# A change to a kernel

A Trainium2 kernel in Tile for eight cores. Each change is traced through the code before it is run; then its result is given, and at the end why.

## The inputs

From the reference program:

~~~python
kernel_name = 'mk_vit_tower_d1_tok_img1024_r4_b16b6e'
~~~

The reference program's inputs, by name, type and shape, before any split over the cores:

~~~text
x: bfloat16 [32, 3, 224, 224]
L0_tok_W: bfloat16 [256, 588]
L0_tok_b: bfloat16 [256]
L0_attn_wq: bfloat16 [256, 256]
L0_attn_wk: bfloat16 [256, 64]
L0_attn_wv: bfloat16 [256, 64]
L0_attn_wo: bfloat16 [256, 256]
L0_ffn_clip_x: bfloat16 [1]
L0_ffn_clip_down: bfloat16 [1]
L0_ffn_w_gate: bfloat16 [704, 256]
L0_ffn_w_up: bfloat16 [704, 256]
L0_ffn_w_down: bfloat16 [256, 704]
~~~

## The kernel

This version passes the check below. Lines that stand in the diff are not repeated here, as marked.

~~~python
import numpy as np
import concourse.bass as bass
from concourse import mybir
from concourse.libnrt import PhysicalAddress, get_dma_mask_from_physical, logical_to_physical_core_id
BF = mybir.dt.bfloat16
F16 = mybir.dt.float16
F32 = mybir.dt.float32
I16 = mybir.dt.int16
ALU = mybir.AluOpType
ACTF = mybir.ActivationFunctionType
X = mybir.AxisListType.X
POOL = mybir.EngineType.Pool
SP = mybir.EngineType.SP
NB = 4
NI = 704
NIC = 6
def input_shard_spec():
    return {"x": (("core_a", "core_b", "hbm"), None, None, None)}
def _tables():
    half = 8
    inv_freq = 1.0 / 10000.0 ** (np.arange(half, dtype=np.float32) / half)
    ang = np.arange(256, dtype=np.float32)[:, None] * inv_freq[None, :].astype(np.float32)
    cos, sin = np.cos(ang), np.sin(ang)
# ... lines 24 to 59 stand in the diff
        wkv_n = ct([128, 2, 128], BF, "wkv_n")
        wo_s = ct([128, 2, 256], BF, "wo_s")
        wqx = ct([128, 2, 512], BF, "wqx")
        wkx = ct([128, 2, 2, 128], BF, "wkx")
        gu_n = ct([128, 2, NIC, 256], BF, "gu_n")
# ... lines 65 to 284 stand in the diff
                ptf = pO.tile([1, 128], F32, name="po")
                T.transpose(ptf[:], red[:], identf[:])
                loc = cp.tile([1, 1], F32, name="loc" + nm)
                V.tensor_reduce(loc[:], ptf[:], X, ALU.max)
                every = cp.tile([1, 8, 1], F32, name="every" + nm)
                with tc.collective(replica_groups=groups, shared_outs=[every[:]], sems=1) as cc:
                    (recv,) = cc.sems
                    inc = cc.remote_dma_broadcast_einops(every[:], loc[:], remote_sem=recv, repeat="R p f -> S p R f")
                    cc.wait_inc(recv, inc, acquire=[every[:]])
                pb = pO.tile([128, 8], F32, name="po")
                T.matmul(pb[:], ones1[:], every[:].rearrange("p r f -> p (r f)"), start=True, stop=True)
                gm = wp.tile([128, 1], F32, name="gm" + nm)
                V.tensor_reduce(gm[:], pb[:], X, ALU.max)
                s = cp.tile([128, 1], F32, name="s" + nm)
                inv = cp.tile([128, 1], F32, name="inv" + nm)
# ... lines 300 to 306 stand in the diff
                    sl = slice(512 * tq, 512 * tq + 512)
                    V.tensor_scalar(q16[:], x2T[:, k, sl], inv1[:], 127.0, ALU.mult, ALU.min)
                    V.tensor_scalar(x2q[:, k, sl], q16[:], -128.0, None, ALU.max)
            sc1 = cp.tile([128, 2, NIC], F32, name="sc1")
            V.tensor_scalar(sc1[:], wsc[:], s1[:], None, ALU.mult)
        hr = cp.tile([128, NIC, 1024], BF, name="hr")
        mx2 = cp.tile([128, NIC], F32, name="mx2")
        hq = cp.tile([128, NIC, 1024], BF, name="hq")
        with tc.psum_pool(name="ps_g", bufs=2) as pg, tc.psum_pool(name="ps_u", bufs=2) as pu, tc.sbuf_pool(name="work2", bufs=2) as w2:
            for c in range(NIC):
                g_ = pg.tile([128, 1024], F32, name="g_")
                u_ = pu.tile([128, 1024], F32, name="u_")
                for (ps, w) in ((g_, wgT), (u_, wuT)):
                    for k in range(2):
                        for tq in range(2):
                            sl = slice(512 * tq, 512 * tq + 512)
                            T.matmul(ps[:, sl], w[:, k, 128 * c:128 * c + 128], x2q[:, k, sl], start=(k == 0), stop=(k == 1))
# ... lines 324 to 330 stand in the diff
            for b in range(NB):
                q16 = wp.tile([128, NIC, 256], I16, name="q16b")
                sl = slice(256 * b, 256 * b + 256)
                V.tensor_scalar(q16[:], hr[:, :, sl], inv2[:], 127.0, ALU.mult, ALU.min)
                V.tensor_scalar(hq[:, :, sl], q16[:], -128.0, None, ALU.max)
                pdt = pd.tile([128, 2, 256], F32, name="pdt")
                for t in range(2):
                    for c in range(NIC):
                        T.matmul(pdt[:, t, :], hq[:, c, 256 * b + 128 * t:256 * b + 128 * t + 128], wdT[:, c, :], start=(c == 0), stop=(c == NIC - 1))
                V.scalar_tensor_tensor(o_s[:, b].rearrange("p t d -> p (t d)"), pdt[:].rearrange("p t d -> p (t d)"), s2[:], h1_s[:, b].rearrange("p t d -> p (t d)"), ALU.mult, ALU.add)
            every = cp.tile([128, 8, NB, 512], BF, name="everyo")
            oview = out[:, :, :].rearrange("(r b) (t p) d -> r p b t d", r=8, p=128)
            with tc.collective(replica_groups=groups, shared_outs=[every[:]], sems=4, stream="gather") as cc:
                for arm in tc.SwitchCoreId([POOL, SP], n=128):
                    r = arm.logical % 8
                    base = arm.logical - r
                    dphys = logical_to_physical_core_id(base, arm.node_id_4, trn_type="TRN2")
                    dst = PhysicalAddress.from_phys(dphys, node_id=arm.node_id_4)
                    if r == 0:
                        cc.wait_entry_barrier(synchronizes=[every[:]])
                        tot = 0
                        for rr in range(1, 8):
                            s_ = logical_to_physical_core_id(base + rr, arm.node_id_4, trn_type="TRN2")
                            tot += bin(get_dma_mask_from_physical(s_, dphys)).count("1")
                        for b in range(NB):
                            nc.sync.dma_start(oview[0, :, b], o_s[:, b])
                        for b in range(NB):
                            cc.wait_inc(cc.sems[b], tot, acquire=[every[:, :, b, :]])
                            for t in range(2):
                                nc.sync.dma_start(out[:, :, :].rearrange("(r b) (t p) d -> b t p r d", r=8, p=128)[b, t][:, 1:8], every[:, 1:8, b, 256 * t:256 * t + 256])
                    else:
                        mask_ = get_dma_mask_from_physical(arm.pa.phys, dphys)
                        for b in range(NB):
                            cc.remote_dma(every[:, r, b, :], o_s[:, b].rearrange("p t d -> p (t d)"), remote_sem=cc.sems[b], pid=dst.pnc, routing_id=dst.rid, dma_engine_mask=mask_)
~~~

## The check

Each version is built for the chip and then run in the instruction-level simulator with its race detector on. The run must end, and the outputs must be finite and agree with the reference within bounds. A version can fail by a data race, a semaphore race, a deadlock, NaN or inf, wrong values, a read of memory that it has not written, or a refusal by the build. The simulator fills memory that was never written with NaN and refuses most reads of bytes that still belong to an earlier tile. Tile gives a tile its slot at its first write; tiles of one tag take their slots in the order in which the code first writes them, while other ready work may be reordered; a deadlock over slots is found when the kernel is built.

## Change 1, to the kernel above

~~~diff
--- before.py
+++ after.py
@@ -24,36 +24,39 @@
     p = np.arange(128)
     d = p % 8
     r = p % 32
-    cq = np.where((r < 16)[:, None], cos[:, d].T, sin[:, d].T)
-    tab = np.concatenate([cq, cos[:, d].T, sin[:, d].T], axis=1).astype(np.float16)
+    sgn = np.where(p % 16 < 8, -1.0, 1.0)[:, None]
+    ssin = sgn * sin[:, d].T
+    cq = np.where((r < 16)[:, None], cos[:, d].T, ssin)
+    tab = np.concatenate([cq, cos[:, d].T, ssin], axis=1).astype(np.float16)
     ident = np.eye(128, dtype=np.float32)
     t = np.arange(128)
     tri = np.where(t[:, None] > t[None, :], -1e30, 0.0).astype(np.float32)
-    mask = np.concatenate([tri, tri], axis=1)
+    full = np.full((128, 128), -1e30, np.float32)
+    zero = np.zeros((128, 128), np.float32)
+    mask = np.concatenate([tri, tri, tri.T, full, zero, tri.T], axis=1)
     return tab, ident, mask
 def kernel(tc, ins, outs):
+    import ml_dtypes
     nc = tc.nc
     out = outs[0]
     groups = [list(range(8))]
     V, S, G, T = nc.vector, nc.scalar, nc.gpsimd, nc.tensor
     tab_np, ident_np, mask_np = _tables()
     tab_d = nc.inline_tensor(tab_np, name="ropetab")
-    import ml_dtypes
     identb_d = nc.inline_tensor(ident_np.astype(ml_dtypes.bfloat16), name="identb")
     ident16_d = nc.inline_tensor(ident_np.astype(np.float16), name="ident16")
     identf_d = nc.inline_tensor(ident_np, name="identf")
     mask_d = nc.inline_tensor(mask_np.astype(ml_dtypes.bfloat16), name="maskb")
     ones_d = nc.inline_tensor(np.ones((1, 7168), dtype=ml_dtypes.bfloat16), name="onesrow")
-    S.preload_act_table_set("natural_log_exp_and_others")
     with tc.sbuf_pool(name="const", bufs=1) as cp:
         def ct(shape, dt, name):
             return cp.tile(shape, dt, name=name)
         identb = ct([128, 128], BF, "identb_s")
         ident16 = ct([128, 128], F16, "ident16_s")
         identf = ct([128, 128], F32, "identf_s")
-        mask = ct([128, 256], BF, "mask_s")
+        mask = ct([128, 768], BF, "mask_s")
         tab = ct([128, 768], F16, "tab_s")
-        wt_n = ct([128, 1176 + 320], BF, "wt_n")
+        wt_n = ct([128, 2, 896], BF, "wt_n")
         x_s = ct([128, NB, 8, 224], BF, "x_s")
         wT = ct([128, 14, 256], BF, "wT")
         wq_n = ct([128, 2, 256], BF, "wq_n")
@@ -65,220 +68,311 @@
         d_n = ct([128, 2, NI], BF, "d_n")
         clip = ct([128, 2], BF, "clip_s")
         sig = ct([128, 2], F32, "sig")
+        eps = ct([128, 1], F32, "eps_s")
         wgT = ct([128, 2, 768], BF, "wgT")
         wuT = ct([128, 2, 768], BF, "wuT")
         wdT = ct([128, NIC, 256], BF, "wdT")
         wsc = ct([128, 2, NIC], F32, "wsc")
         wds = ct([128, 2], F32, "wds")
+        am = ct([128, 2, NIC], F32, "am")
+        iw = ct([128, 2, NIC], F32, "iw")
+        amd = ct([128, 2], F32, "amd")
+        iwd = ct([128, 2], F32, "iwd")
+        guq = ct([128, 2, NIC, 256], BF, "guq")
+        gu16 = ct([128, 2, NIC, 256], I16, "gu16")
+        dq = ct([128, 2, 768], BF, "dq")
+        d16 = ct([128, 2, 704], I16, "d16")
         h_s = ct([128, NB, 2, 256], F32, "h_s")
         h1_s = ct([128, NB, 2, 256], F32, "h1_s")
         x2T = ct([128, 2, 1024], F16, "x2T")
         x2q = ct([128, 2, 1024], BF, "x2q")
-        mx1 = ct([128, 8], F32, "mx1")
+        mx1 = ct([128, NB], F32, "mx1")
+        recs = ct([128, NB, 2, 2, 8], F32, "recs")
         ones1 = ct([1, 128], F32, "ones1")
-        nc.sync.dma_start(wt_n[:, 0:1176].rearrange("p (c k) -> p c k", c=2), ins["L0_tok_W"][:, :].rearrange("(c p) k -> p c k", p=128))
+        onesc = ct([128, 1], F32, "onesc")
+        vas = [ct([128, 2, 4, 17], F16, f"va{i}") for i in range(2)]
+        def load_x(eng, b, hf):
+            for c in range(3):
+                eng.dma_start(
+                    x_s[64 * hf + 14 * c:64 * hf + 14 * c + 14, b, :, :],
+                    ins["x"][b, c, 112 * hf:112 * hf + 112, :].rearrange("(g i) w -> i g w", i=14))
+        V.memset(wt_n[:, :, 588:896], 0.0)
+        nc.sync.dma_start(wt_n[:, :, 0:588], ins["L0_tok_W"][:, :].rearrange("(c p) k -> p c k", p=128))
         nc.scalar.dma_start(identb[:], identb_d[:])
-        V.memset(wt_n[:, 1176:1496], 0.0)
-        V.memset(wT[:].bitcast(mybir.dt.uint32), 0)
-        V.memset(ones1[:], 1.0)
-        for b in range(NB):
-            for hf in range(2):
-                eng = nc.sync if hf == 0 else nc.scalar
-                for c in range(3):
-                    eng.dma_start(
-                        x_s[64 * hf + 14 * c:64 * hf + 14 * c + 14, b, :, :],
-                        ins["x"][b, c, 112 * hf:112 * hf + 112, :].rearrange("(g i) w -> i g w", i=14))
+        nc.gpsimd.dma_start(wt_n[:, :, 588:589], ins["L0_tok_b"][:].rearrange("(c p) -> p c", p=128).unsqueeze(2))
         for hf in range(2):
             nc.gpsimd.dma_start(x_s[64 * hf + 42:64 * hf + 43, :, :, :].rearrange("p a b c -> p (a b c)"), ones_d[:, :])
+        load_x(nc.sync, 0, 0)
+        load_x(nc.scalar, 0, 1)
+        S.preload_act_table_set("natural_log_exp_and_others")
         nc.gpsimd.dma_start(wq_n[:], ins["L0_attn_wq"][:, :].rearrange("(c p) k -> p c k", p=128))
         nc.gpsimd.dma_start(wkv_n[:, :, 0:64], ins["L0_attn_wk"][:, :].rearrange("(c p) k -> p c k", p=128))
         nc.gpsimd.dma_start(wkv_n[:, :, 64:128], ins["L0_attn_wv"][:, :].rearrange("(c p) k -> p c k", p=128))
+        nc.gpsimd.dma_start(ident16[:], ident16_d[:])
         nc.gpsimd.dma_start(tab[:], tab_d[:])
         nc.gpsimd.dma_start(mask[:], mask_d[:])
+        for b in range(1, NB):
+            for hf in range(2):
+                load_x(nc.sync, b, hf)
         nc.sync.dma_start(wo_s[:], ins["L0_attn_wo"][:, :].rearrange("(c p) k -> p c k", p=128))
         for k, nm in enumerate(["L0_ffn_w_gate", "L0_ffn_w_up"]):
             nc.sync.dma_start(gu_n[:, k, 0:5, :], ins[nm][0:640, :].rearrange("(c p) k -> p c k", p=128))
             nc.sync.dma_start(gu_n[0:64, k, 5, :], ins[nm][640:704, :])
         nc.sync.dma_start(d_n[:], ins["L0_ffn_w_down"][:, :].rearrange("(c p) k -> p c k", p=128))
-        nc.gpsimd.dma_start(ident16[:], ident16_d[:])
-        nc.gpsimd.dma_start(identf[:], identf_d[:])
-        nc.gpsimd.dma_start(clip[:, 0:1], ins["L0_ffn_clip_x"][:].unsqueeze(0).broadcast_to([128, 1]))
-        nc.gpsimd.dma_start(clip[:, 1:2], ins["L0_ffn_clip_down"][:].unsqueeze(0).broadcast_to([128, 1]))
-        wq5 = wq_n[:].rearrange("p c (h t d) -> p c h t d", h=16, t=2)
-        wx5 = wqx[:].rearrange("p c (h u t d) -> p c h u t d", h=16, u=2, t=2)
-        wk5 = wkv_n[:, :, 0:64].rearrange("p c (h t d) -> p c h t d", h=4, t=2)
-        wkx6 = wkx[:].rearrange("p c n (h u t d) -> p c n h u t d", h=4, u=2, t=2)
-        for c in range(2):
-            G.tensor_copy(wx5[:, c, :, 0], wq5[:, c])
-            G.tensor_copy(wx5[:, c, :, 1, 1], wq5[:, c, :, 0])
-            G.tensor_scalar(wx5[:, c, :, 1, 0], wq5[:, c, :, 1], -1.0, 0.0, ALU.mult, ALU.add)
-            for u in range(2):
-                G.tensor_copy(wkx6[:, c, 0, :, u], wk5[:, c])
-                G.tensor_copy(wkx6[:, c, 1, :, u, 1], wk5[:, c, :, 0])
-                G.tensor_scalar(wkx6[:, c, 1, :, u, 0], wk5[:, c, :, 1], -1.0, 0.0, ALU.mult, ALU.add)
-        with tc.psum_pool(name="ps_w", bufs=2) as pw:
-            for grp in range(4):
-                js = range(grp * 4, min(14, grp * 4 + 4))
-                pt = pw.tile([128, 4, 256], BF, name="pwt")
-                for jj, j in enumerate(js):
+        nc.sync.dma_start(identf[:], identf_d[:])
+        nc.sync.dma_start(clip[:, 0:1], ins["L0_ffn_clip_x"][:].unsqueeze(0).broadcast_to([128, 1]))
+        nc.sync.dma_start(clip[:, 1:2], ins["L0_ffn_clip_down"][:].unsqueeze(0).broadcast_to([128, 1]))
+        G.memset(eps[:], 1e-5)
+        G.memset(ones1[:], 1.0)
+        G.memset(onesc[:], 1.0)
+        for va in vas:
+            G.memset(va[:, :, :, 16:17], 1.0)
+        G.memset(guq[64:128, :, 5, :], 0.0)
+        G.memset(wsc[64:128, :, 5:6], 0.0)
+        G.memset(dq[:, :, 704:768], 0.0)
+        ENG = {mybir.EngineType.PE, mybir.EngineType.Activation, mybir.EngineType.DVE, POOL}
+        pm_ = tc.psum_pool(name="ps_mm", bufs=2)
+        pS_ = tc.psum_pool(name="ps_s", bufs=2)
+        pO_ = tc.psum_pool(name="ps_o", bufs=2)
+        wp_ = tc.sbuf_pool(name="work", bufs=2)
+        with pm_ as pm, pS_ as pS, pO_ as pO, wp_ as wp, tc.manual_schedule(engines=ENG):
+            for grp in range(2):
+                n = 8 if grp == 0 else 6
+                pt = pS.tile([128, 8, 256], BF, name="ps")
+                for jj in range(n):
+                    j = 8 * grp + jj
                     for ec in range(2):
-                        for hf in range(2):
-                            src = wt_n[:, 588 * ec + j:588 * ec + j + 14 * 42].rearrange("p (m s) -> p m s", s=14)[:, :, 0]
-                            T.transpose(pt[64 * hf:64 * hf + 42, jj, 128 * ec:128 * ec + 128], src, identb[:])
-                n = len(js)
-                for hf in range(2):
-                    eng = V.tensor_copy if hf == 0 else S.copy
-                    eng(wT[64 * hf:64 * hf + 42, grp * 4:grp * 4 + n, :], pt[64 * hf:64 * hf + 42, 0:n, :])
-            for hf in range(2):
-                nc.sync.dma_start(wT[64 * hf + 42:64 * hf + 43, 0, :], ins["L0_tok_b"][:].unsqueeze(0))
-        _es = []
-        ps_mm = tc.psum_pool(name="ps_mm", bufs=2)
-        ps_s = tc.psum_pool(name="ps_s", bufs=2)
-        ps_o = tc.psum_pool(name="ps_o", bufs=1)
-        ps_t = tc.psum_pool(name="ps_t", bufs=1)
-        wk_pool = tc.sbuf_pool(name="work", bufs=2)
-        with ps_mm as pm, ps_s as pS, ps_o as pO, ps_t as pT, wk_pool as wp:
-            def layernorm(src, dst, dt):
+                        s_ = wt_n[:, ec, :].rearrange("p (m s) -> p m s", s=14)[:, :, j].unsqueeze(1).broadcast_to([128, 2, 64])
+                        T.transpose(pt[:, jj, 128 * ec:128 * ec + 128], s_, identb[:])
+                V.tensor_copy(wT[:, 8 * grp:8 * grp + 4, :], pt[:, 0:4, :])
+                S.copy(wT[:, 8 * grp + 4:8 * grp + n, :], pt[:, 4:n, :])
+            wq5 = wq_n[:].rearrange("p c (h t d) -> p c h t d", h=16, t=2)
+            wx5 = wqx[:].rearrange("p c (h u t d) -> p c h u t d", h=16, u=2, t=2)
+            wk5 = wkv_n[:, :, 0:64].rearrange("p c (h t d) -> p c h t d", h=4, t=2)
+            wkx6 = wkx[:].rearrange("p c n (h u t d) -> p c n h u t d", h=4, u=2, t=2)
+            for c in range(2):
+                G.tensor_copy(wx5[:, c, :, 0], wq5[:, c])
+                G.tensor_copy(wx5[:, c, :, 1, 1], wq5[:, c, :, 0])
+                G.tensor_copy(wx5[:, c, :, 1, 0], wq5[:, c, :, 1])
+            for c in range(2):
+                for u in range(2):
+                    V.tensor_copy(wkx6[:, c, 0, :, u], wk5[:, c])
+                    V.tensor_copy(wkx6[:, c, 1, :, u, 1], wk5[:, c, :, 0])
+                    V.tensor_copy(wkx6[:, c, 1, :, u, 0], wk5[:, c, :, 1])
+            def ln_stats(src, wp):
                 st = wp.tile([128, 2, 6], F32, name="st")
                 mv = wp.tile([128, 2, 2], F32, name="mv")
+                for t in range(2):
+                    V.bn_stats(st[:, t, :], src[:, t, :])
+                for t in range(2):
+                    V.bn_aggr(mv[:, t, :], st[:, t, :])
+                return mv
+            def ln_norm(src, dst, mv, wp, eng):
                 rs = wp.tile([128, 2], F32, name="rs")
-                for t in range(2):
-                    V.bn_stats(st[:, t, :], src[:, t, :])
-                    V.bn_aggr(mv[:, t, :], st[:, t, :])
-                V.tensor_scalar(rs[:], mv[:, :, 1], 1e-5, None, ALU.add)
-                S.activation(rs[:], rs[:], ACTF.Ln)
+                S.activation(rs[:], mv[:, :, 1], ACTF.Ln, bias=eps[:])
                 S.activation(rs[:], rs[:], ACTF.Exp, scale=-0.5)
                 for t in range(2):
-                    V.tensor_scalar(dst[:, t, :], src[:, t, :], mv[:, t, 0:1], rs[:, t:t + 1], ALU.subtract, ALU.mult)
-            for b in range(NB):
-                ph = [pm.tile([128, 512], F32, name="mm") for _ in range(2)]
-                for j in range(14):
+                    eng.tensor_scalar(dst[:, t, :], src[:, t, :], mv[:, t, 0:1], rs[:, t:t + 1], ALU.subtract, ALU.mult)
+            def transpose4(dst, src, pm):
+                pt = pm.tile([128, 2, 256], F16, name="mm")
+                for t in range(2):
+                    for k in range(2):
+                        T.transpose(pt[:, k, 128 * t:128 * t + 128], src[:, t, 128 * k:128 * k + 128], ident16[:])
+                V.tensor_copy(dst, pt[:])
+            def qkv_q(cc, xT, qx, pm):
+                pq = pm.tile([128, 512], F32, name="mm")
+                for u in range(2):
+                    for k in range(2):
+                        T.matmul(pq[:, 256 * u:256 * u + 256], wqx[:, k, 128 * (2 * cc + u):128 * (2 * cc + u) + 128], xT[:, k, :], start=(k == 0), stop=(k == 1))
+                V.tensor_tensor(qx[:, 2 * cc:2 * cc + 2, :], pq[:].rearrange("p (u s) -> p u s", u=2), tab[:, 0:256].unsqueeze(1).broadcast_to([128, 2, 256]), ALU.mult)
+            def qkv_kv(xT, kr, va, pm, wp):
+                pk = pm.tile([128, 512], F32, name="mm")
+                for u in range(2):
+                    for k in range(2):
+                        T.matmul(pk[:, 256 * u:256 * u + 256], wkx[:, k, u, :], xT[:, k, :], start=(k == 0), stop=(k == 1))
+                ktmp = wp.tile([128, 512], F16, name="ktmp")
+                V.tensor_tensor(ktmp[:], pk[:], tab[:, 256:768], ALU.mult)
+                V.tensor_tensor(kr[:], ktmp[:, 0:256], ktmp[:, 256:512], ALU.add)
+                pv = pm.tile([128, 512], F32, name="mm")
+                for t in range(2):
+                    for k in range(2):
+                        T.matmul(pv[:, 64 * t:64 * t + 64], xT[:, k, 128 * t:128 * t + 128], wkv_n[:, k, 64:128], start=(k == 0), stop=(k == 1))
+                V.tensor_copy(va[:, :, :, 0:16], pv[:, 0:128].rearrange("p (t g d) -> p t g d", t=2, g=4))
+            D = [dict() for _ in range(NB)]
+            def tok(b, js):
+                d = D[b]
+                if "ph" not in d:
+                    d["ph"] = [pm.tile([128, 512], F32, name="mm") for _ in range(2)]
+                for j in js:
                     K = 43 if j == 0 else 42
                     for hf in range(2):
                         lhsT = x_s[64 * hf:64 * hf + K, b, :, :].rearrange("p g (x j) -> p g x j", j=14)[:, :, :, j]
-                        T.matmul(ph[hf][:, 0:256], lhsT, wT[64 * hf:64 * hf + K, j, :], start=(j == 0), stop=(j == 13))
-                for hf in range(2):
-                    S.copy(h_s[:, b, hf, :], ph[hf][:, 0:256])
-                xn = wp.tile([128, 2, 256], F16, name="xn")
-                layernorm(h_s[:, b], xn, BF)
-                xT = wp.tile([128, 2, 256], F16, name="xT")
-                pt = pT.tile([128, 2, 256], F16, name="pt")
-                for t in range(2):
-                    for k in range(2):
-                        T.transpose(pt[:, k, 128 * t:128 * t + 128], xn[:, t, 128 * k:128 * k + 128], ident16[:])
-                V.tensor_copy(xT[:], pt[:])
-                qx = wp.tile([128, 4, 256], F16, name="qx")
-                for cc in range(2):
-                    pq = pm.tile([128, 512], F32, name="mm")
-                    for u in range(2):
-                        for k in range(2):
-                            T.matmul(pq[:, 256 * u:256 * u + 256], wqx[:, k, 128 * (2 * cc + u):128 * (2 * cc + u) + 128], xT[:, k, :], start=(k == 0), stop=(k == 1))
-                    V.tensor_tensor(qx[:, 2 * cc:2 * cc + 2, :], pq[:].rearrange("p (u s) -> p u s", u=2), tab[:, 0:256].unsqueeze(1).broadcast_to([128, 2, 256]), ALU.mult)
-                pk = pm.tile([128, 512], F32, name="mm")
-                for u in range(2):
-                    for k in range(2):
-                        T.matmul(pk[:, 256 * u:256 * u + 256], wkx[:, k, u, :], xT[:, k, :], start=(k == 0), stop=(k == 1))
-                ktmp = wp.tile([128, 512], F16, name="ktmp")
-                V.tensor_tensor(ktmp[:], pk[:], tab[:, 256:768], ALU.mult)
-                kr = wp.tile([128, 256], F16, name="kr")
-                V.tensor_tensor(kr[:], ktmp[:, 0:256], ktmp[:, 256:512], ALU.add)
-                pv = pm.tile([128, 512], F32, name="mm")
-                for t in range(2):
-                    for k in range(2):
-                        T.matmul(pv[:, 64 * t:64 * t + 64], xT[:, k, 128 * t:128 * t + 128], wkv_n[:, k, 64:128], start=(k == 0), stop=(k == 1))
-                va = wp.tile([128, 2, 4, 17], F16, name="va")
-                G.memset(va[:, :, :, 16:17], 1.0)
-                V.tensor_copy(va[:, :, :, 0:16], pv[:, 0:128].rearrange("p (t g d) -> p t g d", t=2, g=4))
-                at = wp.tile([128, 2, 256], F16, name="at")
-                for hh in range(2):
-                    po = pO.tile([128, 2, 8, 17], F32, name="po")
-                    for ccc in range(2):
-                        c = 2 * hh + ccc
-                        for jp in range(2):
-                            ps = pS.tile([128, 2, 512], F32, name="ps")
-                            for u in range(2):
-                                T.matmul(ps[:, u, 0:256], identb[:], mask[:], start=True, stop=False, skip_group_check=True)
-                            for u in range(2):
-                                j = 2 * jp + u
-                                r0 = 32 * j
-                                o0 = ps[:, u, 0:512].rearrange("p (a s) -> p a s", a=2)[:, :, 0:128]
-                                T.matmul(o0, kr[r0:r0 + 32, 0:128], qx[r0:r0 + 32, c, :], start=False, stop=True, skip_group_check=True)
-                                T.matmul(ps[:, u, 128:256], kr[r0:r0 + 32, 128:256], qx[r0:r0 + 32, c, 128:256], start=False, stop=True, skip_group_check=True)
-                            pp = wp.tile([128, 2, 384], BF, name="pp")
-                            S.activation(pp[:], ps[:, :, 0:384], ACTF.Exp, scale=0.25)
-                            for u in range(2):
-                                j = 2 * jp + u
-                                hl = 4 * ccc + j
-                                T.matmul(po[:, 0, hl, :], pp[:, u, 0:128], va[:, 0, j, :], start=True, stop=True, skip_group_check=True)
-                                T.matmul(po[:, 1, hl, :], pp[:, u, 256:384], va[:, 0, j, :], start=True, stop=False, skip_group_check=True)
-                                T.matmul(po[:, 1, hl, :], pp[:, u, 128:256], va[:, 1, j, :], start=False, stop=True, skip_group_check=True)
-                    rec = wp.tile([128, 2, 8], F32, name="rec")
-                    V.reciprocal(rec[:], po[:, :, :, 16])
-                    V.tensor_tensor(at[:].rearrange("p t (x h d) -> p t x h d", x=2, h=8)[:, :, hh], po[:, :, :, 0:16], rec[:].unsqueeze(3).broadcast_to([128, 2, 8, 16]), ALU.mult)
-                pt = pT.tile([128, 2, 256], F16, name="pt")
-                for t in range(2):
-                    for k in range(2):
-                        T.transpose(pt[:, k, 128 * t:128 * t + 128], at[:, t, 128 * k:128 * k + 128], ident16[:])
+                        T.matmul(d["ph"][hf][:, 0:256], lhsT, wT[64 * hf:64 * hf + K, j, :], start=(j == 0), stop=(j == 13))
+            def pre(b, k):
+                d = D[b]
+                if k == 0:
+                    tok(b, range(7))
+                elif k == 1:
+                    tok(b, range(7, 14))
+                elif k == 2:
+                    for hf in range(2):
+                        S.copy(h_s[:, b, hf, :], d["ph"][hf][:, 0:256])
+                    d["mv"] = ln_stats(h_s[:, b], wp)
+                elif k == 3:
+                    d["xn"] = wp.tile([128, 2, 256], F16, name="xn")
+                    ln_norm(h_s[:, b], d["xn"], d["mv"], wp, V if b == 0 else G)
+                elif k == 4:
+                    d["xT"] = wp.tile([128, 2, 256], F16, name="xT")
+                    transpose4(d["xT"][:], d["xn"], pm)
+                elif k == 5:
+                    d["qx"] = wp.tile([128, 4, 256], F16, name="qx")
+                    for cc in range(2):
+                        qkv_q(cc, d["xT"], d["qx"], pm)
+                elif k == 6:
+                    d["kr"] = wp.tile([128, 256], F16, name="kr")
+                    d["va"] = vas[b % 2]
+                    qkv_kv(d["xT"], d["kr"], d["va"], pm, wp)
+            def scores(g):
+                b, it = divmod(g, 8)
+                d = D[b]
+                c, jp = divmod(it, 2)
+                kr, qx = d["kr"], d["qx"]
+                ps = pS.tile([128, 2, 512], F32, name="ps")
+                d["ps", it] = ps
+                for u in range(2):
+                    T.matmul(ps[:, u, 0:256], identb[:], mask[:, 0:256], start=True, stop=False, skip_group_check=True)
+                for u in range(2):
+                    r0 = 32 * (2 * jp + u)
+                    o0 = ps[:, u, 0:512].rearrange("p (a s) -> p a s", a=2)[:, :, 0:128]
+                    T.matmul(o0, kr[r0:r0 + 32, 0:128], qx[r0:r0 + 32, c, :], start=False, stop=True, skip_group_check=True)
+                for u in range(2):
+                    r0 = 32 * (2 * jp + u)
+                    T.matmul(ps[:, u, 128:256], kr[r0:r0 + 32, 128:256], qx[r0:r0 + 32, c, 128:256], start=False, stop=True, skip_group_check=True)
+            def expo(g):
+                b, it = divmod(g, 8)
+                d = D[b]
+                d["pp", it] = wp.tile([128, 2, 384], BF, name="pp")
+                S.activation(d["pp", it][:], d["ps", it][:, :, 0:384], ACTF.Exp, scale=0.25)
+            def pvmm(g):
+                b, it = divmod(g, 8)
+                d = D[b]
+                c, jp = divmod(it, 2)
+                hh, ccc = divmod(c, 2)
+                pp, va = d["pp", it], d["va"]
+                if ccc == 0 and jp == 0:
+                    d["po", hh] = pO.tile([128, 2, 8, 17], F32, name="po")
+                po = d["po", hh]
+                for u in range(2):
+                    j = 2 * jp + u
+                    hl = 4 * ccc + j
+                    T.matmul(po[:, 0, hl, :], pp[:, u, 0:128], va[:, 0, j, :], start=True, stop=True, skip_group_check=True)
+                    T.matmul(po[:, 1, hl, :], pp[:, u, 256:384], va[:, 0, j, :], start=True, stop=False, skip_group_check=True)
+                    T.matmul(po[:, 1, hl, :], pp[:, u, 128:256], va[:, 1, j, :], start=False, stop=True, skip_group_check=True)
+            def attn_norm(b, hh):
+                d = D[b]
+                if hh == 0:
+                    d["at"] = wp.tile([128, 2, 256], F16, name="at")
+                po = d["po", hh]
+                V.reciprocal(recs[:, b, hh], po[:, :, :, 16])
+                V.tensor_tensor(d["at"][:].rearrange("p t (x h d) -> p t x h d", x=2, h=8)[:, :, hh], po[:, :, :, 0:16], recs[:, b, hh].unsqueeze(3).broadcast_to([128, 2, 8, 16]), ALU.mult)
+            def attn_out(b, at, pm, wp):
                 aT = wp.tile([128, 2, 256], F16, name="aT")
-                V.tensor_copy(aT[:], pt[:])
+                transpose4(aT[:], at, pm)
+                return aT
+            def wo_res(b, aT, pm, wp):
                 pw_ = pm.tile([128, 512], F32, name="mm")
                 for t in range(2):
                     for k in range(2):
                         T.matmul(pw_[:, 256 * t:256 * t + 256], aT[:, k, 128 * t:128 * t + 128], wo_s[:, k, :], start=(k == 0), stop=(k == 1))
                 V.tensor_tensor(h1_s[:, b].rearrange("p t d -> p (t d)"), pw_[:], h_s[:, b].rearrange("p t d -> p (t d)"), ALU.add)
-                xn2 = wp.tile([128, 2, 256], F16, name="xn2")
-                layernorm(h1_s[:, b], xn2, F16)
-                for t in range(2):
-                    V.tensor_reduce(mx1[:, 2 * b + t:2 * b + t + 1], xn2[:, t, :], X, ALU.max, apply_absolute_value=True)
-                pt = pT.tile([128, 2, 256], F16, name="pt")
-                for t in range(2):
-                    for k in range(2):
-                        T.transpose(pt[:, k, 128 * t:128 * t + 128], xn2[:, t, 128 * k:128 * k + 128], ident16[:])
-                V.tensor_copy(x2T[:, :, 256 * b:256 * b + 256], pt[:])
-            def quant(dst, src, inv, n, p):
-                tmp = wp.tile([128, 1024], I16, name="qtmp")
-                V.tensor_scalar(tmp[0:p, 0:n], src, inv, None, ALU.mult)
-                V.tensor_copy(dst, tmp[0:p, 0:n])
-            am = wp.tile([128, 2, NIC], F32, name="am")
-            iw = wp.tile([128, 2, NIC], F32, name="iw")
-            guq = cp.tile([128, 2, NIC, 256], BF, name="guq")
-            V.memset(guq[64:128, :, 5, :], 0.0)
-            V.memset(wsc[64:128, :, 5:6], 0.0)
-            for k in range(2):
+                return ln_stats(h1_s[:, b], wp)
+            def post(b, k):
+                d = D[b]
+                last = b == NB - 1
+                if k == 0:
+                    attn_norm(b, 1)
+                elif k == 1:
+                    d["aT"] = attn_out(b, d["at"], pm, wp)
+                elif k == 2:
+                    d["mv2"] = wo_res(b, d["aT"], pm, wp)
+                elif k == 3:
+                    d["xn2"] = wp.tile([128, 2, 256], F16, name="xn2")
+                    ln_norm(h1_s[:, b], d["xn2"], d["mv2"], wp, V if last else G)
+                elif k == 4:
+                    (V if last else G).tensor_reduce(mx1[:, b:b + 1], d["xn2"][:].rearrange("p t d -> p (t d)"), X, ALU.max, apply_absolute_value=True)
+                    transpose4(x2T[:, :, 256 * b:256 * b + 256], d["xn2"], pm)
+            def fw_am(k):
+                for (p, c0, c1) in ((128, 0, 3), (128, 3, 5), (64, 5, 6)):
+                    (V if c0 == 0 else V).tensor_reduce(am[0:p, k, c0:c1], gu_n[0:p, k, c0:c1, :], X, ALU.max, apply_absolute_value=True)
                 for (p, c0, c1) in ((128, 0, 5), (64, 5, 6)):
-                    V.tensor_reduce(am[0:p, k, c0:c1], gu_n[0:p, k, c0:c1, :], X, ALU.max, apply_absolute_value=True)
                     V.tensor_scalar(wsc[0:p, k, c0:c1], am[0:p, k, c0:c1], 1.0 / 127.0, None, ALU.mult)
                     V.reciprocal(iw[0:p, k, c0:c1], wsc[0:p, k, c0:c1])
-                for c in range(NIC):
-                    p = 128 if c < 5 else 64
-                    quant(guq[0:p, k, c, :], gu_n[0:p, k, c, :], iw[0:p, k, c:c + 1], 256, p)
-                dstT = wgT if k == 0 else wuT
-                for c in range(0, NIC, 2):
-                    pt = pT.tile([128, 2, 256], BF, name="pt")
-                    for u in range(2):
-                        for kk in range(2):
-                            T.transpose(pt[:, kk, 128 * u:128 * u + 128], guq[:, k, c + u, 128 * kk:128 * kk + 128], identb[:])
-                    S.copy(dstT[:, :, 128 * c:128 * c + 256], pt[:])
-            amd = wp.tile([128, 2], F32, name="amd")
-            iwd = wp.tile([128, 2], F32, name="iwd")
-            V.tensor_reduce(amd[:], d_n[:], X, ALU.max, apply_absolute_value=True)
-            V.tensor_scalar(wds[:], amd[:], 1.0 / 127.0, None, ALU.mult)
-            V.reciprocal(iwd[:], wds[:])
-            dq = cp.tile([128, 2, 768], BF, name="dq")
-            V.memset(dq[:, :, 704:768], 0.0)
-            for c in range(2):
-                tmp = wp.tile([128, 1024], I16, name="qtmp")
-                V.tensor_scalar(tmp[:, 0:704], d_n[:, c, :], iwd[:, c:c + 1], None, ALU.mult)
-                V.tensor_scalar(dq[:, c, 0:704], tmp[:, 0:704], wds[:, c:c + 1], None, ALU.mult)
-            for ic in range(0, NIC, 2):
-                pt = pT.tile([128, 2, 256], BF, name="pt")
+            def fw_q(k, c):
+                p = 128 if c < 5 else 64
+                G.tensor_scalar(gu16[0:p, k, c, :], gu_n[0:p, k, c, :], iw[0:p, k, c:c + 1], None, ALU.mult)
+                G.tensor_copy(guq[0:p, k, c, :], gu16[0:p, k, c, :])
+            def fw_t(k, c):
+                pt = pm.tile([128, 2, 256], BF, name="mm")
+                for u in range(2):
+                    for kk in range(2):
+                        T.transpose(pt[:, kk, 128 * u:128 * u + 128], guq[:, k, c + u, 128 * kk:128 * kk + 128], identb[:])
+                S.copy((wgT, wuT)[k][:, :, 128 * c:128 * c + 256], pt[:])
+            def fd_am():
+                V.tensor_reduce(amd[:], d_n[:], X, ALU.max, apply_absolute_value=True)
+                V.tensor_scalar(wds[:], amd[:], 1.0 / 127.0, None, ALU.mult)
+                V.reciprocal(iwd[:], wds[:])
+            def fd_q(c):
+                G.tensor_scalar(d16[:, c, :], d_n[:, c, :], iwd[:, c:c + 1], None, ALU.mult)
+                G.tensor_scalar(dq[:, c, 0:704], d16[:, c, :], wds[:, c:c + 1], None, ALU.mult)
+            def fd_t(ic):
+                pt = pm.tile([128, 2, 256], BF, name="mm")
                 for u in range(2):
                     for c in range(2):
                         T.transpose(pt[:, u, 128 * c:128 * c + 128], dq[:, c, 128 * (ic + u):128 * (ic + u) + 128], identb[:])
                 S.copy(wdT[:, ic:ic + 2, :], pt[:])
-            S.activation(sig[:], clip[:], ACTF.Exp, scale=-1.0)
-            V.tensor_scalar(sig[:], sig[:], 1.0, 127.0, ALU.add, ALU.mult)
-            V.reciprocal(sig[:], sig[:])
+            def sigma():
+                S.activation(sig[:], clip[:], ACTF.Exp, scale=-1.0)
+                V.tensor_scalar(sig[:], sig[:], 1.0, 127.0, ALU.add, ALU.mult)
+                V.reciprocal(sig[:], sig[:])
+            slots = {}
+            def at_slot(g, f, *a):
+                slots.setdefault(g, []).append((f, a))
+            for b in range(NB):
+                if b > 0:
+                    s0 = 0 if b == 1 else 8 * (b - 1) - 2
+                    for k in range(7):
+                        at_slot(s0 + k, pre, b, k)
+                at_slot(8 * b + 5, attn_norm, b, 0)
+                for k in range(5):
+                    at_slot(8 * b + 8 + k, post, b, k)
+            at_slot(7, fw_am, 0)
+            at_slot(9, fw_am, 1)
+            at_slot(11, fd_am)
+            at_slot(11, sigma)
+            for c in range(6):
+                at_slot(8 + c, fw_q, 0, c)
+                at_slot(14 + c, fw_q, 1, c)
+            at_slot(20, fd_q, 0)
+            at_slot(22, fd_q, 1)
+            for c in range(3):
+                at_slot(13 + c, fw_t, 0, 2 * c)
+                at_slot(21 + c, fw_t, 1, 2 * c)
+                at_slot(29 + c, fd_t, 2 * c)
+            for k in range(7):
+                pre(0, k)
+            scores(0)
+            NG = 8 * NB
+            for g in range(NG + 5):
+                if g + 1 < NG:
+                    scores(g + 1)
+                if g < NG:
+                    expo(g)
+                if 0 <= g - 1 < NG:
+                    pvmm(g - 1)
+                for f, a in slots.pop(g, []):
+                    f(*a)
+            assert not slots
+        with tc.psum_pool(name="ps_x", bufs=1) as pO, tc.sbuf_pool(name="workx", bufs=2) as wp:
             def global_max(mx, n, which, nm):
                 red = wp.tile([128, 1], F32, name="red" + nm)
                 V.tensor_reduce(red[:], mx, X, ALU.max)
@@ -300,7 +394,7 @@
                 V.tensor_scalar(s[:], gm[:], sig[:, which:which + 1], None, ALU.mult)
                 V.reciprocal(inv[:], s[:])
                 return s, inv
-            s1, inv1 = global_max(mx1[:], 8, 0, "1")
+            s1, inv1 = global_max(mx1[:], NB, 0, "1")
             for k in range(2):
                 for tq in range(2):
                     q16 = wp.tile([128, 512], I16, name="q16")
@@ -324,7 +418,7 @@
                 sil = w2.tile([128, 1024], BF, name="sil")
                 S.activation(sil[:], g_[:], ACTF.Silu, scale=sc1[:, 0, c:c + 1])
                 V.scalar_tensor_tensor(hr[:, c, :], u_[:], sc1[:, 1, c:c + 1], sil[:], ALU.mult, ALU.mult)
-                V.tensor_reduce(mx2[:, c:c + 1], hr[:, c, :], X, ALU.max, apply_absolute_value=True)
+                (V if c == NIC - 1 else G).tensor_reduce(mx2[:, c:c + 1], hr[:, c, :], X, ALU.max, apply_absolute_value=True)
         with tc.psum_pool(name="ps_o2", bufs=1) as pO, tc.psum_pool(name="ps_d", bufs=4) as pd, tc.sbuf_pool(name="work3", bufs=2) as wp:
             s2, inv2 = global_max(mx2[:], NIC, 1, "2")
             o_s = cp.tile([128, NB, 2, 256], BF, name="o_s")
~~~

### Trace

1. The hunks, in order.
 - `_tables`: the sine columns get a sign, `ssin`. `mask` grows to 768 columns.
 - Tiles: `mask` [128,768]; `wt_n` becomes [128,2,896]. New in the `ct` list: `eps`, `am`, `iw`, `amd`, `iwd`, `guq`, `gu16`, `dq`, `d16`, `recs`, `onesc`, `vas`. `mx1` narrows to NB columns.
 - Loads: the bias goes to column 588 of `wt_n`; the memset of `wT` and the bias DMA into `wT` go; loads are reordered.
 - Pools: `ps_mm`, `ps_s`, `ps_o` with bufs=2 each; `ps_w` and `ps_t` go. Everything in their `with` block sits under `tc.manual_schedule(engines=ENG)`, ENG holding PE, Activation, DVE and Pool.
 - The body is cut into `pre`, `scores`, `expo`, `pvmm`, `post`, `fw_*`, `fd_*`; the loop over g calls `scores`, `expo` and `pvmm` itself, and `at_slot(g, ...)` places `pre` for b > 0, `post`, `fw_*` and `fd_*`. All transposes that went into `ps_t` now use tag "mm" of `pm`.
 - Later: `ps_x`, `workx`; `global_max(mx1[:], NB, ...)`; Pool takes five of the six `mx2` reductions.

2. Sign of the rotation. `wx5[:, c, :, 1, 0]` now holds the t=1 half without -1. In the layout (h u t d) the t=0 rows are those with p % 16 < 8, and `sgn` is -1 exactly there. For q, r < 16 selects cosine (u=0) and r >= 16 selects `ssin` (u=1). For k, the n=1 product uses columns 512:768 of `tab`, again `ssin`. The value is the same as before; this closes.

3. Who writes all of `wT`? The source is `wt_n[:, ec, :]` as (m s) with s=14: 896/14 = 64 values of m, broadcast twice, giving 128 columns. Rows 64*hf+m for m < 42 get weight column 14*m+j. Row m=42 gets column 588+j: the bias for j=0 and memset zeros otherwise. Group 0 fills 0:4 and 4:8, group 1 fills 8:12 and 12:14. All 14 planes are written on 128 partitions, so dropping the memset is harmless. K=43 at j=0 meets the row of ones. Does the bias DMA race the memset of 588:896? Both touch one tile, and Tile orders overlapping writes. Whether the builder's `transpose` takes the step-0 operand is not shown; the verdict does not rest on it.

4. PSUM space. "mm" is at most 512 fp32 = 2048 B, two slots, 2 banks. "ps" is 4096 B (also [128,8,256] bf16), two slots, 4 banks. "po" is 2*8*17*4 = 1088 B, padded to one bank, two slots, 2 banks. The sum is 8 banks, which the Trainium skill's PSUM page gives as the whole of PSUM. It fits exactly, so no spare "mm" slot exists.

5. Pipelined attention. At trip g the order is `scores(g+1)`, `expo(g)`, `pvmm(g-1)`, then the slot's list. `scores(g+1)` takes the "ps" slot of g-1, read by `expo(g-1)` one trip earlier: closed. "pp" holds g and g-1: closed. `scores(8)` runs at g=7 and needs `kr` of b=1, made by `pre(1,6)` at slot 6. `scores(16)` at g=15 needs slot 12, `scores(24)` at g=23 needs slot 20. `vas[0]` is rewritten at slot 12 after its last read in `pvmm(7)` at g=8. "po": `attn_norm(b,0)` at 8b+5 follows `pvmm(8b+3)` at 8b+4, and `post(b,0)` at 8b+8 follows `pvmm(8b+7)`. All these close.

6. Row tiles and banks. The reordered score matmuls write `ps[:, u, ...]`; u=0 and u=1 are different 2 KiB banks, so the two row tiles 32*(2*jp+u) never share a bank. `tok` sends hf=0 and hf=1 to two different "mm" tiles. No collision follows.

7. Lifetime of the two `ph` tiles. `d["ph"] = [pm.tile(...) for _ in range(2)]` gives two "mm" tiles. `tok(b, range(7))` in `pre(b,0)` writes both; `tok(b, range(7, 14))` in `pre(b,1)` finishes them; `S.copy(h_s[:, b, hf, :], d["ph"][hf][:, 0:256])` in `pre(b,2)` is their only read. From `pre(b,0)` to `pre(b,2)` both "mm" slots are taken. Does any other "mm" tile get its first write in that span?
 - b=0: the three calls run back to back. No.
 - b=1: slots 0, 1, 2. Those lists hold nothing else. No.
 - b=2: s0 = 8*1-2 = 6, so slots 6, 7, 8. `pre(1,6)` is also at slot 6, but was appended in the b=1 pass and runs first; pk and pv are read by DVE instructions written before. Slot 7 has `fw_am(0)`, slot 8 `post(0,0)` and `fw_q(0,0)`; none uses `pm`. `post(0,1)` comes at 9. No.
 - b=3: s0 = 8*2-2 = 14, so slots 14, 15, 16. `at_slot(13 + c, fw_t, 0, 2 * c)` puts `fw_t(0,0)` at 13, `fw_t(0,2)` at 14 and `fw_t(0,4)` at 15. Yes, twice.

8. Order inside slot 14. The list keeps append order. The b loop runs first, so `pre(3,0)` is ahead of `fw_q(1,0)` and `fw_t(0,2)`. PE therefore gets, in order: 14 matmuls of j=0..6 into both `ph` tiles; then the transposes of `fw_t(0,2)` into `pt = pm.tile([128, 2, 256], BF, name="mm")`. At slot 15 come the matmuls j=7..13, and at slot 16 the two copies.

9. Can `fw_t(0,2)` get a slot? It is the third live "mm" tile of a tag with two slots. A slot comes free only after an `S.copy` of `ph`, which needs matmul j=13. That matmul stands after the transpose in PE's order. The cycle is: transpose waits for release, release waits for copy, copy waits for j=13, and j=13 waits behind the transpose on PE.

10. Could the scheduler move j=7..13 ahead of the transposes? Tile's free scheduler could, since those matmuls need no new slot. Here, however, PE is in `ENG`, handed to `tc.manual_schedule`, and the whole slot table is meaningful only if the written order is kept. The Trainium skill's TensorE page gives only LDWEIGHTS being pulled ahead, with matmuls in program order, so the hardware does not undo it. What remains open is whether `manual_schedule` is strict; its name and its use point to strict.

11. Remaining places. `fw_t(1,...)` at 21..23 and `fd_t` at 29..31 fall after `pre(3,6)` at 20, so they only meet short-lived tiles. `guq` chunks 2 and 3 are made at slots 10 and 11, before 14. `mx1` has NB columns, all written by `post(b,4)`, and `global_max` reads NB. `wsc[64:128, :, 5:6]` and `dq[:, :, 704:768]` are memset. Pool touches only SBUF in its new work. No earlier fault appears.

12. Weighing. The cycle of steps 7 to 9 is independent of timing once PE keeps the written order, and it would be met while the kernel is built. No data hazard was found. The forecast is a deadlock over the "mm" slots at slot 14; the doubt is only whether `manual_schedule` binds PE strictly.

Verdict before the run: it deadlocks (chance of passing: 22 in 100).

### Result

The version was refused by the build.

~~~text
AssertionError: matmul: the stationary operand (lhsT) lowers to [[1792, 128], [0, 2], [14, 64]], which must be a [K, M] pattern with exactly one free dimension (got 3 dims including the partition dim); slice or rearrange lhsT so its free dims merge (the compiler back end: "RHS AP can only have one free dimension")
~~~

## Trying a fix

The message rejects a stationary operand with three dims, `[[1792, 128], [0, 2], [14, 64]]`. One row of `wt_n` [128, 2, 896] is 2 * 896 = 1792 elements. The step 14 over 64 values is `(m s)` with s=14 at column `j`, and the step 0 over 2 is `unsqueeze(1).broadcast_to([128, 2, 64])`. A step of 0 cannot merge with a step of 14. The change introduced this in `s_`, which `T.transpose` loads as `lhsT`. Step 3 had left that operand open. A repair must still fill rows 0:64 and 64:128 of `pt` with the same 64 columns. Two transposes of a [128, 64] source do so, with one free dimension each. The other strided `lhsT`, in `tok`, merges because 16 * 14 = 224 is the step of `g`.

~~~diff
--- before.py
+++ after.py
@@ -143,6 +143,7 @@
                     j = 8 * grp + jj
                     for ec in range(2):
-                        s_ = wt_n[:, ec, :].rearrange("p (m s) -> p m s", s=14)[:, :, j].unsqueeze(1).broadcast_to([128, 2, 64])
-                        T.transpose(pt[:, jj, 128 * ec:128 * ec + 128], s_, identb[:])
+                        s_ = wt_n[:, ec, :].rearrange("p (m s) -> p m s", s=14)[:, :, j]
+                        for hf in range(2):
+                            T.transpose(pt[64 * hf:64 * hf + 64, jj, 128 * ec:128 * ec + 128], s_, identb[:])
                 V.tensor_copy(wT[:, 8 * grp:8 * grp + 4, :], pt[:, 0:4, :])
                 S.copy(wT[:, 8 * grp + 4:8 * grp + n, :], pt[:, 4:n, :])
~~~

Each source is now [128, 64] with step 14, and the two outputs cover all 128 partitions of `pt`, so the copies into `wT` read only written data. The form matches the earlier kernel's transposes at 64 * hf, and no space is added. The refused operand came early in the build, so the cycle of steps 7 to 9 has not been tested: `fw_t(0,2)` at slot 14 still needs a third "mm" tile. A deadlock there is the likeliest next result. Chance of passing: 14 in 100.

The patched version was refused by the build.

~~~text
AssertionError: assertion failed: (engine == EngineType::DVE &&
matches!(axis, AxisListType::X | AxisListType::XY | AxisListType::XYZ |
AxisListType::XYZW)) ||
(engine == EngineType::Pool &&
matches!(axis, AxisListType::C | AxisListType::XYZWC))
~~~

### A second try, on top of the first

The first fault is gone: tracing now gets past the transposes. What it hid is an operator that the build refuses. By the assertion, a reduction over `X` must run on DVE; Pool may only take `C` or `XYZWC`. The change put two such reductions on `G`: in `post` for `k == 4`, where `(V if last else G).tensor_reduce` first reaches Pool at slot 12 with b=0, and for `mx2`, where `G` takes every c but the last. Both belong on `V`, which the `X` axis needs. The cycle of steps 7 to 9 stands in the same code and is met only at scheduling. `fw_t(0,2)` and `fw_t(0,4)` at slots 14 and 15 must follow the copies of `pre(3,2)` at 16, so the three go to 17, 18 and 19.

~~~diff
--- before.py
+++ after.py
@@ -301,5 +301,5 @@
                     ln_norm(h1_s[:, b], d["xn2"], d["mv2"], wp, V if last else G)
                 elif k == 4:
-                    (V if last else G).tensor_reduce(mx1[:, b:b + 1], d["xn2"][:].rearrange("p t d -> p (t d)"), X, ALU.max, apply_absolute_value=True)
+                    V.tensor_reduce(mx1[:, b:b + 1], d["xn2"][:].rearrange("p t d -> p (t d)"), X, ALU.max, apply_absolute_value=True)
                     transpose4(x2T[:, :, 256 * b:256 * b + 256], d["xn2"], pm)
             def fw_am(k):
@@ -357,5 +357,5 @@
             at_slot(22, fd_q, 1)
             for c in range(3):
-                at_slot(13 + c, fw_t, 0, 2 * c)
+                at_slot(17 + c, fw_t, 0, 2 * c)
                 at_slot(21 + c, fw_t, 1, 2 * c)
                 at_slot(29 + c, fd_t, 2 * c)
@@ -420,5 +420,5 @@
                 S.activation(sil[:], g_[:], ACTF.Silu, scale=sc1[:, 0, c:c + 1])
                 V.scalar_tensor_tensor(hr[:, c, :], u_[:], sc1[:, 1, c:c + 1], sil[:], ALU.mult, ALU.mult)
-                (V if c == NIC - 1 else G).tensor_reduce(mx2[:, c:c + 1], hr[:, c, :], X, ALU.max, apply_absolute_value=True)
+                V.tensor_reduce(mx2[:, c:c + 1], hr[:, c, :], X, ALU.max, apply_absolute_value=True)
         with tc.psum_pool(name="ps_o2", bufs=1) as pO, tc.psum_pool(name="ps_d", bufs=4) as pd, tc.sbuf_pool(name="work3", bufs=2) as wp:
             s2, inv2 = global_max(mx2[:], NIC, 1, "2")
~~~

No reduction over `X` is left on Pool. At slots 17 to 19 every "mm" tile is written and read within one call, so at most two are live, and `guq` chunks 0 to 5 are ready after slot 13. `wgT` is read only after the loop. No space is added. The other tags recount to two live tiles at most. The risk left is another Pool form that the build refuses, or a fault seen only when the kernel runs. Chance of passing: 66 in 100.

The patched version passed the check.

The run confirms that the build now takes both repaired forms and that the race detector and the value check find nothing; the patched version was not run on a chip. It cures both refusals. It gives up the single transpose over 128 rows (56 calls in place of 28) and the change's Pool share of the maxima. Moving `fw_t` to slots 17 to 19 was never run alone, so the deadlock it guards against is not proven. The printed lines show no further place to mend.

## Why change 1 failed

Two rules of the build decide the case, each given by its message: a stationary operand has one free dimension, and a Pool `tensor_reduce` does not take axis X.

Before the change, `src` held 42 columns of step 14 for each `hf`, already one free dimension, and every printed `tensor_reduce` was on `V`. Two free dimensions merge only if the outer step is the inner step times the inner count. Here that would be 14*64 = 896, where the broadcast gives 0.

On a chip. The build refuses this version, so no program exists and nothing reaches a chip.

The trace in hindsight. Step 3 went wrong. It saw the operand and wrote "Whether the builder's `transpose` takes the step-0 operand is not shown; the verdict does not rest on it." The verdict did rest on it, and writing out the steps and counts would have shown that they cannot merge.

Step 1 listed that Pool takes five of the six `mx2` reductions, but left out the reduction into `mx1` in `post`, which Pool takes for b = 0 to 2. Step 11 asked of Pool's new work only whether it stays in SBUF. Neither asked whether Pool may reduce along X. Step 11's "No earlier fault appears" and the ranking of step 12 fall with both.

The deadlock of steps 7 to 10 was never run. Its slot arithmetic recounts correctly: `pre(3, 0)` to `pre(3, 2)` sit at 14 to 16, and two `fw_t` calls at 14 and 15. That `manual_schedule` is strict was argued from its name and its use only. Both refusals came before it could show, and the patched version moved those calls away.

To carry over. When a change puts a broadcast or a new view into the stationary operand of a matmul or transpose, write out its [step, count] pairs. Check that the free dimensions merge into one, each outer step being the inner step times the inner count. When it moves an instruction to another engine, check that this engine takes that form, axis included, before tracing slots and order.
